# A change to a kernel

A Trainium2 kernel in raw Bass. Each change is traced through the code before it is run; then its result is given, and at the end why.

## The inputs

The reference program's inputs, by name, type and shape:

~~~text
x: float32 [32, 32, 512]
itok_B_0_15: int32 [32]
itok_B_0_23: int32 [32]
itok_B_0_7: int32 [32]
itok_B_8_3872: int32 [32]
L0_cond_weights: float32 [16, 32, 32]
L1_cond_W: float32 [512, 512]
L1_cond_b: float32 [512]
L1_cond_lora_As: float32 [32, 512, 16]
L1_cond_lora_Bs: float32 [32, 16, 512]
L2_cond_W: float32 [512, 512]
L2_cond_Wr: float32 [8, 512]
L2_cond_A: float32 [8, 16, 512]
L2_cond_B: float32 [8, 512, 16]
L3_cond_log_dt: float32 [32]
L3_cond_C: float32 [32, 64, 2]
L3_cond_log_A_real: float32 [32, 64]
L3_cond_A_imag: float32 [32, 64]
L3_cond_D: float32 [32]
~~~

## The kernel

This version passes the check below. Parts that the changes do not touch are left out, as marked.

~~~python
import math
from contextlib import ExitStack
import numpy as np
import concourse.bass as bass
from concourse import mybir
F32 = mybir.dt.float32
F16 = mybir.dt.float16
I32 = mybir.dt.int32
U32 = mybir.dt.uint32
ALU = mybir.AluOpType
ACT = mybir.ActivationFunctionType
P = 128
WARM = 20
GATHER = 8
WS = 64.0
PARTS_USED = [(0, 0), (1, 0), (0, 1)]
TWO_PI = 2.0 * math.pi
PI_DOWN = 3.1415925
def cut(value, bits):
    m, e = math.frexp(value)
    return math.ldexp(math.floor(math.ldexp(m, bits)), e - bits)
PI_HI = cut(TWO_PI, 12)
PI_LO = TWO_PI - PI_HI
LN2_HI = cut(math.log(2.0), 12)
LN2_LO = math.log(2.0) - LN2_HI
EXP_TERMS = 7
def cond_resid_kernel(nc, x, cond, slot, lang, length, W0, W1, b1, lora_A, lora_B,
                      W2, Wr, A2, B2, log_dt, C, log_A_real, A_imag, D, out):
    NB, NH, T = x.shape
    KC = T // P
    R = lora_A.shape[2]
    E = Wr.shape[0]
    N = A_imag.shape[1]
    NTOK = NB * NH
    G0 = P // NH
    NG0 = NB // G0
    GA = P // R
    NGA = NB // GA
    TA = GA * NH
    NT = NTOK // P
    HT = P // NB
    HALF = NTOK // 2
    LB = 32
    LA = T // LB
    NL = LB + LA
    NTAB = NH * NL
    AW = E * R + E
    CUT = 5 * T // 8
    KPAD = T + P
    assert 2 * N == P and E * R == P and T == KC * P and E == 8
    kern_dram = nc.dram_tensor("conv_kernels", [NH * 2, KPAD], F16)
    with ExitStack() as ctx:
        def sb(name, shape, dt=F32):
            return ctx.enter_context(nc.sbuf_tensor(name, shape, dt))
        def sem(name):
            return ctx.enter_context(nc.semaphore(name))
# ... lines 57 to 66 left out
        slot_bc = sb("slot_bc", [P, NB], I32)
        cond_own = sb("cond_own", [P, NG0, G0])
        slot_own = sb("slot_own", [P, NGA, GA])
        cond_sum = sb("cond_sum", [P, NG0])
        slot_sum = sb("slot_sum", [P, NGA])
        lane = sb("lane", [P, 1], I32)
        lane_mod = sb("lane_mod", [P, 2], I32)
        w0_index = sb("w0_index", [P, NG0], U32)
        lb_index = sb("lb_index", [P, NGA], U32)
        half_pi = sb("half_pi", [P, 1])
        conv_mask = sb("conv_mask", [P, T])
        steps_i = conv_mask[:, :].bitcast(I32)
        lang_bias = sb("lang_bias", [P, E])
        bias_sb = sb("bias_sb", [P, KC])
        x_sb = sb("x_sb", [P, NG0, T])
        w0_blocks = sb("w0_blocks", [P, NG0, NH])
        w0_diag = sb("w0_diag", [P, NG0, P])
        gh16 = sb("gh16", [P, 2, NT, P], F16)
        w1t = sb("w1t", [P, 2, KC, T], F16)
        w2t = sb("w2t", [P, 2, KC, T], F16)
        awt = sb("awt", [P, 2, KC, AW], F16)
# ... lines 88 to 90 left out
        xt16 = sb("xt16", [P, 2, KC, NTOK], F16)
        lora_h = sb("lora_h", [P, NGA, P])
        lora_h16 = sb("lora_h16", [P, 2, NGA, TA], F16)
        x2_sb = sb("x2_sb", [P, 2, NH, NB // 2])
        x2t16 = sb("x2t16", [P, 2, KC, NH, NB], F16)
# ... lines 96 to 105 left out
        def table(i):
            return toep_flat[:, i * NTAB:(i + 1) * NTAB].rearrange("p (h l) -> p h l", h=NH)
# ... lines 108 to 119 left out
        early = w2t[:, :, :, :].rearrange("p c k o -> p (c k o)").bitcast(F32)
        x_flat = x_sb[:, :, :].rearrange("p g t -> p (g t)")
        a2_nat = x_flat[:, 0:T]
        wr_nat = x_flat[0:E, T:2 * T]
        b2_nat = x_flat[:, 2 * T:3 * T].rearrange("p (k e r) -> p k e r", k=KC, e=E)
        zcat = b2t[0:NH, :, :].rearrange("h c o -> h (c o)").bitcast(F32).rearrange("h (i c n) -> h i c n", i=4, c=2)
        SLOTS = 21
        small = early[0:NH, 0:SLOTS * (N + 1)].rearrange("h (i n) -> h i n", i=SLOTS)
        S0 = SLOTS * (N + 1)
        small_i = early[0:NH, S0:S0 + 3 * (N + 1)].bitcast(I32).rearrange("h (i n) -> h i n", i=3)
        S0 += 3 * (N + 1)
        b1_nat = early[0:KC, S0:S0 + P]
        sC = sb("sC", [NH, N, 2])
        sX = sb("sX", [NH, N + 1])
        sAi = sb("sAi", [NH, N])
        zt = sb("zt", [P, 4, NH])
        D_row = sb("D_row", [LA, NH])
        logit = sb("logit", [P, NT, E])
        top_v = sb("top_v", [P, NT, 8])
        top_i = sb("top_i", [P, NT, 8], U32)
        top_f = sb("top_f", [P, NT, 2])
        gdiff = sb("gdiff", [P, NT])
        gexp = sb("gexp", [P, NT])
        gsum = sb("gsum", [P, NT])
        grec = sb("grec", [P, NT])
        gw = sb("gw", [P, NT, 2])
        onehot = sb("onehot", [P, NT, 2, E])
        gates = sb("gates", [P, NT, E])
        gated_h = w0_diag
        conv_out = x2_sb[:, :, :, :].rearrange("p s h b -> p s (h b)")
        bank = [ctx.enter_context(nc.psum_tensor(f"bank{i}", [P, 512], F32)) for i in range(8)]
        full = [sem(f"psum_full{i}") for i in range(8)]
        free = [sem(f"psum_free{i}") for i in range(8)]
        unit = {}
        used = [0] * 8
        def add_unit(key, b):
            unit[key] = (b, used[b])
            used[b] += 1
        for k in range(KC):
            add_unit(("w1t", k), k)
        for g in range(NG0):
            add_unit(("l0", g), (4 + g) % 8)
        add_unit(("z", 0), 4)
        for m in range(KC):
            add_unit(("l1", (m, 0)), m)
        add_unit(("l1", (0, 1)), 6)
        for i in range(NGA // 2):
            add_unit(("la", i), 4 + i)
        add_unit(("l1", (1, 1)), 7)
        add_unit(("w2t", 0), 5)
        add_unit(("w2t", 1), 4)
        add_unit(("l1", (2, 1)), 0)
        add_unit(("z", 1), 6)
        add_unit(("a2t", 0), 1)
        add_unit(("wrt", 0), 2)
        add_unit(("l1", (3, 1)), 3)
        add_unit(("k", 0), 0)
        add_unit(("k", 1), 4)
        add_unit(("w2t", 2), 6)
        add_unit(("w2t", 3), 1)
        add_unit(("b2t", 0), 2)
        l1_order = [(m, n) for n in range(2) for m in range(KC)]
        for i in range(NT // 2):
            add_unit(("aw", i), (7, 6, 4, 5)[i])
        for t in range(NT):
            add_unit(("l2", t), (0, 3, 1, 2)[t % 4])
            add_unit(("x3t", t), 6)
            add_unit(("conv", t), 4 + t % 2)
        for i in range(NT // 2):
            add_unit(("gt", i), 7)
        turn_step = [1] + [2 * i for i in range(1, NT // 2)]
        def ps(key):
            return bank[unit[key][0]]
        def claim(eng, key):
            b, n = unit[key]
            if n:
                eng.wait_ge(free[b], n)
        def await_unit(eng, key):
            b, n = unit[key]
            eng.wait_ge(full[b], n + 1)
        def await_read(eng, key):
            b, n = unit[key]
            eng.wait_ge(free[b], n + 1)
        def full_of(key):
            return full[unit[key][0]]
        def free_of(key):
            return free[unit[key][0]]
        ids_in = sem("ids_in")
        cond_in = sem("cond_in")
        slot_in = sem("slot_in")
        x_in = [sem(f"x_in{g}") for g in range(NG0)]
        w1_in = sem("w1_in")
        w2_in = sem("w2_in")
        a2_in = sem("a2_in")
        b1_in = sem("b1_in")
        b2_in = sem("b2_in")
        bias_ready = sem("bias_ready")
        s4_in = sem("s4_in")
        c_in = sem("c_in")
        d_in = sem("d_in")
        la_in = [sem(f"la_in{j}") for j in range(NGA)]
        w0_in = [sem(f"w0_in{g}") for g in range(NG0)]
        lb_in = [sem(f"lb_in{j}") for j in range(NGA)]
        lane_ready = sem("lane_ready")
        steps_ready = sem("steps_ready")
        w0_index_ready = sem("w0_index_ready")
        lb_index_ready = sem("lb_index_ready")
        lora_zeroed = sem("lora_zeroed")
        ids_ready = sem("ids_ready")
        consts = sem("consts")
        pool_chain = sem("pool_chain")
        chain = sem("dve_chain")
        eye_added1 = sem("eye_added1")
        eye_added2 = sem("eye_added2")
        w0_zeroed = sem("w0_zeroed")
        w0_ready = sem("w0_ready")
        w1t_hi = sem("w1t_hi")
        w1t_ready = sem("w1t_ready")
        half_angle = sem("half_angle")
        half_trig = sem("half_trig")
        rates_ready = sem("rates_ready")
        z_ready = sem("z_ready")
        x1_hi = sem("x1_hi")
        x1_ready = sem("x1_ready")
        la_scaled = sem("la_scaled")
        la_hi = sem("la_hi")
        la_ready = sem("la_ready")
        lb_scaled = sem("lb_scaled")
        lb_hi = sem("lb_hi")
        lb_ready = sem("lb_ready")
        half_mask_ready = sem("half_mask_ready")
        lh_hi = sem("lh_hi")
        lh_ready = sem("lh_ready")
        decay_ready = sem("decay_ready")
        mag_ready = sem("mag_ready")
        angle_ready = sem("angle_ready")
        trig_ready = sem("trig_ready")
        pq_ready = sem("pq_ready")
# ... lines 258 to 282 left out
        def out_rows(t, c0, c1):
            return bass.AP(out.tensor, t * HT * T + c0, [[T, HT], [NH * T, NB], [1, c1 - c0]])
        @block.sync
        def _(sp):
            sp.dma_start(cond_bc[:, :], bass.AP(cond.tensor, 0, [[0, P], [1, NB]])).then_inc(cond_in, 16)
            sp.dma_start(slot_bc[:, :], bass.AP(slot.tensor, 0, [[0, P], [1, NB]])).then_inc(slot_in, 16)
            def load_x(g):
                sp.dma_start(x_sb[:, g, :], x[g * G0:(g + 1) * G0].rearrange("b c t -> (b c) t")).then_inc(x_in[g], 16)
            sp.dma_start(w1_nat[:, :, :], W1.rearrange("(k p) i -> p k i", p=P)).then_inc(w1_in, 16)
            for g in range(NG0 // 2):
                load_x(g)
            sp.wait_ge(slot_in, 16)
            for b0 in range(0, NB, GATHER):
                regs = [sp.alloc_register(f"slot{b0 + i}") for i in range(GATHER)]
                sp.load(regs, slot_bc[0:1, b0:b0 + GATHER])
                for i, reg in enumerate(regs):
                    row = sp.snap(reg, min_val=0, max_val=lora_A.shape[0] - 1)
                    sp.dma_start(la_sb[:, b0 + i, :],
                                 lora_A[bass.ds(row, 1)].rearrange("s (p k) r -> p (s k r)", p=P)).then_inc(
                                     la_in[(b0 + i) // GA], 16)
                    for g in range(NG0 // 2, NG0)[2 * (b0 + i):2 * (b0 + i) + 2]:
                        load_x(g)
            for k in range(KC):
                await_unit(sp, ("w1t", k))
            sp.dma_start(w2_nat[:, :, :], W2.rearrange("(k p) i -> p k i", p=P)).then_inc(w2_in, 16)
            for g in range(NG0):
                await_unit(sp, ("l0", g))
            sp.dma_start(a2_nat, A2.rearrange("e r i -> (e r) i")).then_inc(a2_in, 16)
            sp.dma_start(wr_nat, Wr).then_inc(a2_in, 16)
            for k in range(KC):
                sp.dma_start(b2_nat[:, k], B2[:, k * P:(k + 1) * P, :].rearrange("e p r -> p e r")).then_inc(b2_in, 16)
            sp.dma_start(D_row[:, :], bass.AP(D.tensor, 0, [[0, LA], [1, NH]])).then_inc(d_in, 16)
            sp.dma_start(ids_i[:, 0:1], lang.rearrange("(b a) -> b a", a=1)).then_inc(ids_in, 16)
            sp.dma_start(ids_i[:, 1:2], length.rearrange("(b a) -> b a", a=1)).then_inc(ids_in, 16)
            sp.wait_ge(k_ready, 1)
            sp.dma_start(kern_rows[:, 0:T].rearrange("(h c) (a b) -> a (h c) b", c=2, b=LB),
                         k16[:, :, :, :].rearrange("a h c b -> a (h c) b")).then_inc(k_put, 16)
            sp.wait_ge(k_put, 16)
            sp.wait_ge(zeros_put, 16)
            for g in range(NT):
                rows = 2 * HT
                src = bass.AP(kern_rows.tensor, g * rows * KPAD, [[1, P], [KPAD, rows], [1, T]])
                sp.dma_start(toep[:, g * HT:(g + 1) * HT, :, :].rearrange("p h c t -> p (h c) t"),
                             src).then_inc(toep_in[g], 16)
            for t in range(NT - 1):
                sp.wait_ge(out_ready, t + 1)
                sp.dma_start(out_rows(t, 0, T), out_sb[:, t % 4, :]).then_inc(out_put[t % 4], 16)
            sp.wait_ge(last_ready, 1)
            sp.dma_start(out_rows(NT - 1, 0, CUT), out_sb[:, (NT - 1) % 4, 0:CUT]).then_inc(out_put[4], 16)
            for i in range(4):
                sp.wait_ge(out_put[i], 16 * len(range(i, NT - 1, 4)))
            sp.wait_ge(out_put[4], 16 * 2)
        @block.gpsimd
        def _(pool):
            count = [0]
            def link(ins):
                count[0] += 1
                ins.then_inc(pool_chain, 1)
                pool.wait_ge(pool_chain, count[0])
            nc.gpsimd.iota(lane[:, :], pattern=[[0, 1]], base=0, channel_multiplier=1).then_inc(lane_ready, 1)
            for mask, blocks, rows, value in ((w0_mask, G0, NH, 1.0), (lora_mask, GA, R, 2.0 / WS)):
# ... lines 344 to 346 left out
                nc.gpsimd.affine_select(out=mask[:, :], in_=mask[:, :], compare_op=ALU.is_ge, fill=0.0,
                                        base=rows - 1, pattern=[[rows, blocks]],
                                        channel_multiplier=-1).then_inc(consts, 1)
            link(nc.gpsimd.memset(ident[:, :], 0.0))
            nc.gpsimd.affine_select(out=ident[:, :], in_=ident[:, :], compare_op=ALU.not_equal, fill=1.0, base=0,
                                    pattern=[[-1, P]], channel_multiplier=1).then_inc(consts, 1)
            W0_rows = W0.rearrange("s c d -> (s c) d")
            pool.wait_ge(w0_index_ready, 1)
            for g in range(NG0):
                pool.indirect_dma_start(out=w0_blocks[:, g, :], out_offset=None, in_=W0_rows,
                                        in_offset=bass.IndirectOffsetOnAxis(w0_index[:, g:g + 1], 0)).then_inc(w0_in[g], 16)
# ... lines 358 to 366 left out
            pool.wait_ge(steps_ready, 3)
            await_read(pool, ("z", 0))
            nc.gpsimd.tensor_tensor(tab_th, zt[:, 1, :].unsqueeze(2).to_broadcast([P, NH, NL]),
                                    powers[:, :].unsqueeze(1).to_broadcast([P, NH, NL]), ALU.mult).then_inc(decay_ready, 1)
            nc.gpsimd.tensor_tensor(tab_mag, zt[:, 0, :].unsqueeze(2).to_broadcast([P, NH, NL]),
                                    powers[:, :].unsqueeze(1).to_broadcast([P, NH, NL]), ALU.mult).then_inc(decay_ready, 1)
            def la_low(j):
                pool.wait_ge(la_hi, j + 1)
                B = slice(j * GA, (j + 1) * GA)
                nc.gpsimd.tensor_tensor(la16[:, 1, :, B], la_sb[:, B, :].rearrange("p b (k r) -> p k b r", k=KC),
                                        la16[:, 0, :, B], ALU.subtract).then_inc(la_ready, 1)
            la_low(0)
            nc.gpsimd.iota(steps_i, pattern=[[1, T]], base=0, channel_multiplier=0).then_inc(steps_ready, 1)
            link(nc.gpsimd.memset(zeros16[:, :], 0.0))
            pool.dma_start(kern_rows[:, T:], zeros16[:, :]).then_inc(zeros_put, 16)
            for j in range(1, NGA):
                la_low(j)
            for j in range(NGA):
                pool.wait_ge(lb_hi, j + 1)
                nc.gpsimd.tensor_tensor(lb16[:, 1, j, :], lb_sb[:, j, :], lb16[:, 0, j, :],
                                        ALU.subtract).then_inc(lb_ready, 1)
            pool.wait_ge(w2_in, 16)
            for k in range(KC):
                d = w2_nat[:, k, k * P:(k + 1) * P]
                nc.gpsimd.tensor_tensor(d, d, ident[:, :], ALU.add).then_inc(eye_added2, 1)
            for i, (m, n) in enumerate(l1_order[:-1]):
                pool.wait_ge(x2_hi, i + 1)
                dst = x2t16[:, :, m, :, n * (NB // 2):(n + 1) * (NB // 2)]
                nc.gpsimd.tensor_tensor(dst[:, 1], x2_sb[:, i % 2], dst[:, 0], ALU.subtract).then_inc(x2_ready, 1)
            pool.wait_ge(d_in, 16)
            link(nc.gpsimd.tensor_scalar(D_row[:, :], D_row[:, :], ident[0:LA, LA - 1:LA], WS, ALU.mult, ALU.mult))
            await_read(pool, ("k", 0))
            await_read(pool, ("k", 1))
            nc.gpsimd.tensor_tensor(k64[:, :, LB - 1], k64[:, :, LB - 1], D_row[:, :], ALU.add).then_inc(d_added, 1)
            pool.wait_ge(k_hi, 1)
            nc.gpsimd.tensor_tensor(k16[:, :, 1, :], k64[:, :, :], k16[:, :, 0, :], ALU.subtract).then_inc(k_ready, 1)
            for t in range(NT):
                c = slice(0, T)
                if t < NT - 1:
                    await_read(pool, ("conv", t))
                else:
                    pool.wait_ge(last_masked, 1)
                    c = slice(CUT, T)
                if t >= 4:
                    pool.wait_ge(out_put[t % 4], 16 * (t // 4))
                nc.gpsimd.tensor_tensor(out_sb[:, t % 4, c], conv_out[:, t % 2, c], x_sb[:, t, c],
                                        ALU.add).then_inc(out_ready, 1)
        @block.scalar
        def _(act):
            act.dma_start(sX[:, 0:N], log_A_real).then_inc(s4_in, 16)
            act.dma_start(sX[:, N:N + 1], log_dt.rearrange("(h a) -> h a", a=1)).then_inc(s4_in, 16)
            act.dma_start(sAi[:, :], A_imag).then_inc(s4_in, 16)
            act.dma_start(sC[:, :, :], C).then_inc(c_in, 16)
            act.dma_start(b1_nat, b1.rearrange("(k p) -> k p", p=P)).then_inc(b1_in, 16)
            for k in range(KC):
                await_unit(act, ("w1t", k))
                nc.scalar.activation(w1t[:, 0, k, :], ps(("w1t", k))[:, :], ACT.Copy, scale=WS).then_inc(w1t_hi, 1)
            def x1_high(g):
                await_unit(act, ("l0", g))
                nc.scalar.activation(xt16[:, 0, :, g * P:(g + 1) * P],
                                     ps(("l0", g))[:, :].rearrange("p (k n) -> p k n", k=KC), ACT.Copy).then_inc(x1_hi, 1)
            for g in range(NG0):
                x1_high(g)
            def la_high(j):
                act.wait_ge(la_in[j], 16 * GA)
                B = slice(j * GA, (j + 1) * GA)
                nc.scalar.activation(la_sb[:, B, :], la_sb[:, B, :], ACT.Copy, scale=WS).then_inc(la_scaled, 1)
                act.wait_ge(la_scaled, j + 1)
                nc.scalar.activation(la16[:, 0, :, B], la_sb[:, B, :].rearrange("p b (k r) -> p k b r", k=KC),
                                     ACT.Copy).then_inc(la_hi, 1)
            def lb_high(j):
                act.wait_ge(lb_in[j], 16)
                nc.scalar.activation(lb_sb[:, j, :], lb_sb[:, j, :], ACT.Copy, scale=WS).then_inc(lb_scaled, 1)
                act.wait_ge(lb_scaled, j + 1)
                nc.scalar.activation(lb16[:, 0, j, :], lb_sb[:, j, :], ACT.Copy).then_inc(lb_hi, 1)
            la_high(0)
            for j in range(NGA):
                lb_high(j)
            act.wait_ge(decay_ready, 2)
            nc.scalar.activation(tab_mag, tab_mag, ACT.Exp).then_inc(mag_ready, 1)
            la_high(1)
            act.wait_ge(half_angle, 2)
            nc.scalar.activation(small[:, 10, 0:N], small[:, 8, 0:N], ACT.Sin).then_inc(half_trig, 1)
            nc.scalar.activation(small[:, 11, 0:N], small[:, 9, 0:N], ACT.Sin).then_inc(half_trig, 1)
            la_high(2)
            la_high(3)
            act.wait_ge(angle_ready, 2)
            nc.scalar.activation(trig_b[0:N], tab_abs[0:N, :, 0:LB], ACT.Sin, bias=half_pi[0:N, :],
                                 scale=-1.0).then_inc(trig_ready, 1)
            nc.scalar.activation(trig_b[N:P], tab_th[N:P, :, 0:LB], ACT.Sin).then_inc(trig_ready, 1)
            nc.scalar.activation(cos_a, tab_abs[:, :, LB:NL], ACT.Sin, bias=half_pi[:, :],
                                 scale=-1.0).then_inc(trig_ready, 1)
            nc.scalar.activation(sin_a, tab_th[:, :, LB:NL], ACT.Sin).then_inc(trig_ready, 1)
            for i in range(NGA // 2):
                J = slice(2 * i, 2 * i + 2)
                await_read(act, ("la", i))
                for q in range(2):
                    rows = slice(q * N, (q + 1) * N)
                    ins = nc.scalar.activation(lora_h16[rows, 0, J, q * P:(q + 1) * P], lora_h[rows, J, :], ACT.Copy)
                ins.then_inc(lh_hi, 1)
            def w2t_high(k):
                await_unit(act, ("w2t", k))
                nc.scalar.activation(w2t[:, 0, k, :], ps(("w2t", k))[:, :], ACT.Copy, scale=WS).then_inc(w2_hi, 1)
            def a2_high():
                await_unit(act, ("a2t", 0))
                nc.scalar.activation(awt[:, 0, :, 0:P], ps(("a2t", 0))[:, :].rearrange("p (k n) -> p k n", k=KC),
                                     ACT.Copy, scale=WS).then_inc(a2_hi, 1)
                await_unit(act, ("wrt", 0))
                nc.scalar.activation(awt[:, 0, :, P:AW], ps(("wrt", 0))[:, 0:KC * E].rearrange("p (k n) -> p k n", k=KC),
                                     ACT.Copy, scale=WS).then_inc(a2_hi, 1)
            def b2_high():
                await_unit(act, ("b2t", 0))
                nc.scalar.activation(b2t[:, 0, :], ps(("b2t", 0))[:, :], ACT.Copy, scale=WS).then_inc(b2_hi, 1)
            act.wait_ge(bias_ready, 1)
            for i, (m, n) in enumerate(l1_order):
                await_unit(act, ("l1", (m, n)))
                if i >= 2:
                    act.wait_ge(x2_ready, i - 1)
                nc.scalar.activation(x2_sb[:, i % 2], ps(("l1", (m, n)))[:, :].rearrange("p (b h) -> p h b", h=NH),
                                     ACT.Identity, bias=bias_sb[:, m:m + 1],
                                     scale=1.0 / WS).then_inc(free_of(("l1", (m, n))), 1)
                await_read(act, ("l1", (m, n)))
                nc.scalar.activation(x2t16[:, 0, m, :, n * (NB // 2):(n + 1) * (NB // 2)], x2_sb[:, i % 2],
                                     ACT.Copy).then_inc(x2_hi, 1)
# ... lines 491 to 499 left out
            HH = NH // 2
# ... lines 501 to 509 left out
            def gh_high(i):
                await_unit(act, ("gt", i))
                nc.scalar.activation(gh16[:, 0, 2 * i:2 * i + 2, :],
                                     ps(("gt", i))[:, 0:2 * P].rearrange("p (t n) -> p t n", t=2), ACT.Copy).then_inc(gt_hi, 1)
            def x3_sum(t):
                await_unit(act, ("l2", t))
                nc.scalar.activation(x_sb[:, t, :], ps(("l2", t))[:, :], ACT.Copy, scale=1.0 / WS).then_inc(free_of(("l2", t)), 1)
            def x3t_high(t):
                await_unit(act, ("x3t", t))
                nc.scalar.activation(xt16[:, 0, :, t * P:(t + 1) * P],
                                     ps(("x3t", t))[:, :].rearrange("p (k n) -> p k n", k=KC), ACT.Copy).then_inc(x3t_hi, 1)
# ... lines 521 to 530 left out
        def _(dve):
            count = [0]
            V = nc.vector
            def link(ins):
                count[0] += 1
                ins.then_inc(chain, 1)
                dve.wait_ge(chain, count[0])
            def exp_parts(src, w, slot0, islot, between=None):
                ki, p2 = small_i[:, islot, 0:w], small_i[:, islot + 1, 0:w]
                r, q = small[:, slot0, 0:w], small[:, slot0 + 1, 0:w]
                link(V.tensor_scalar(ki, src, 1.0 / math.log(2.0), None, ALU.mult))
                link(V.scalar_tensor_tensor(r, ki, -LN2_HI, src, ALU.mult, ALU.add))
                link(V.scalar_tensor_tensor(r, ki, -LN2_LO, r, ALU.mult, ALU.add))
                link(V.tensor_scalar(q, r, 1.0 / math.factorial(EXP_TERMS), None, ALU.mult))
                for n in range(EXP_TERMS - 1, 0, -1):
                    link(V.scalar_tensor_tensor(q, q, 1.0 / math.factorial(n), r, ALU.add, ALU.mult))
                if between:
                    between[0]()
                link(V.tensor_scalar(p2, ki, 127.0, 0.0, ALU.add, ALU.max))
                if between:
                    between[1]()
                link(V.tensor_scalar(p2, p2, 23, None, ALU.logical_shift_left))
                return q, p2.bitcast(F32)
            def reduce_angle(th, ki):
                link(V.tensor_scalar(ki, th, 1.0 / TWO_PI, None, ALU.mult))
                for part in (PI_HI, PI_LO):
                    link(V.scalar_tensor_tensor(th, ki, -part, th, ALU.mult, ALU.add))
                link(V.tensor_scalar(th, th, PI_DOWN, -PI_DOWN, ALU.min, ALU.max))
            V.memset(half_pi[:, :], math.pi / 2)
            V.memset(lora_h16[:, :, :, :], 0.0).then_inc(lora_zeroed, 1)
            V.memset(w0_diag[:, :, :], 0.0).then_inc(w0_zeroed, 1)
            dve.wait_ge(cond_in, 16)
            dve.wait_ge(consts, 1)
            link(V.tensor_tensor(cond_own[:, :, :], cond_bc[:, :].rearrange("p (g b) -> p g b", g=NG0),
                                 w0_mask[:, :].unsqueeze(1).to_broadcast([P, NG0, G0]), ALU.mult))
            link(V.reduce_sum(cond_sum[:, :], cond_own[:, :, :], axis=mybir.AxisListType.X))
            dve.wait_ge(lane_ready, 1)
            link(V.tensor_scalar(lane_mod[:, 0:1], lane[:, :], NH - 1, None, ALU.bitwise_and))
            link(V.tensor_scalar(lane_mod[:, 1:2], lane[:, :], R - 1, None, ALU.bitwise_and))
            V.scalar_tensor_tensor(w0_index[:, :], cond_sum[:, :], float(NH), lane_mod[:, 0:1].to_broadcast([P, NG0]),
                                   ALU.mult, ALU.add).then_inc(w0_index_ready, 1)
            dve.wait_ge(slot_in, 16)
            dve.wait_ge(consts, 2)
            link(V.tensor_tensor(slot_own[:, :, :], slot_bc[:, :].rearrange("p (g b) -> p g b", g=NGA),
                                 lora_mask[:, :].unsqueeze(1).to_broadcast([P, NGA, GA]), ALU.mult))
            link(V.reduce_sum(slot_sum[:, :], slot_own[:, :, :], axis=mybir.AxisListType.X))
            V.scalar_tensor_tensor(lb_index[:, :], slot_sum[:, :], R * WS / 2.0, lane_mod[:, 1:2].to_broadcast([P, NGA]),
                                   ALU.mult, ALU.add).then_inc(lb_index_ready, 1)
            V.tensor_tensor(half_mask[:, :], lora_mask[:, 0:G0], lora_mask[:, G0:GA], ALU.add).then_inc(half_mask_ready, 1)
            def w0_blocks_of(g0, g1):
                for g in range(g0, g1):
                    dve.wait_ge(w0_in[g], 16)
                for b in range(G0):
                    own = slice(b * NH, (b + 1) * NH)
                    ins = V.tensor_tensor(w0_diag[own, g0:g1, own], w0_blocks[own, g0:g1, :],
                                          ident[own, own].unsqueeze(1).to_broadcast([NH, g1 - g0, NH]), ALU.add)
                ins.then_inc(w0_ready, g1 - g0)
            def w1_eye():
                dve.wait_ge(w1_in, 16)
                for k in range(KC):
                    d = w1_nat[:, k, k * P:(k + 1) * P]
                    V.tensor_tensor(d, d, ident[:, :], ALU.add).then_inc(eye_added1, 1)
            def w1t_low(k):
                dve.wait_ge(w1t_hi, k + 1)
                V.scalar_tensor_tensor(w1t[:, 1, k, :], ps(("w1t", k))[:, :], WS, w1t[:, 0, k, :],
                                       ALU.mult, ALU.subtract).then_inc(free_of(("w1t", k)), 1)
            def x1_low(g):
                dve.wait_ge(x1_hi, g + 1)
                V.tensor_tensor(xt16[:, 1, :, g * P:(g + 1) * P], ps(("l0", g))[:, :].rearrange("p (k n) -> p k n", k=KC),
                                xt16[:, 0, :, g * P:(g + 1) * P], ALU.subtract).then_inc(free_of(("l0", g)), 1)
            dve.wait_ge(s4_in, 16 * 3)
            dve.wait_ge(consts, 3)
            dve.wait_ge(w0_zeroed, 1)
            q, p2 = exp_parts(sX[:, :], N + 1, 0, 0, between=(w1_eye, lambda: w0_blocks_of(0, 1)))
            w0_blocks_of(1, 2)
            rates = small[:, 2, :]
            link(V.scalar_tensor_tensor(rates, q, 1.0, p2, ALU.add, ALU.mult))
            rate, dt = small[:, 2, 0:N], small[:, 2, N:N + 1]
            dre, dim = small[:, 3, 0:N], small[:, 4, 0:N]
            V.tensor_scalar(dre, rate, dt, -1.0, ALU.mult, ALU.mult).then_inc(rates_ready, 1)
            V.tensor_scalar(dim, sAi[:, :], dt, None, ALU.mult).then_inc(rates_ready, 1)
            dve.wait_ge(rates_ready, 2)
            for half in range(2):
                V.tensor_copy(zcat[:, 0, half, :], dre).then_inc(z_ready, 1)
                V.tensor_copy(zcat[:, 1, half, :], dim).then_inc(z_ready, 1)
            w0_blocks_of(2, 4)
            w1t_low(0)
            w1t_low(1)
            w0_blocks_of(4, 6)
            x1_low(0)
            w1t_low(2)
            w1t_low(3)
            w0_blocks_of(6, 7)
            x1_low(1)
            w0_blocks_of(7, 8)
            x1_low(2)
            x1_low(3)
            await_unit(dve, ("z", 0))
            V.tensor_copy(zt[:, 0:2, :].rearrange("p a h -> p (a h)"), ps(("z", 0))[:, 0:2 * NH]).then_inc(free_of(("z", 0)), 1)
            V.tensor_copy(bias_sb[:, :], ps(("z", 0))[:, 2 * NH:2 * NH + KC]).then_inc(bias_ready, 1)
            for g in range(4, NG0):
                x1_low(g)
            ha, hc = small[:, 8, 0:N], small[:, 9, 0:N]
            link(V.tensor_scalar(ha, dim, 0.5, None, ALU.mult))
            reduce_angle(ha, small_i[:, 2, 0:N])
            link(V.tensor_scalar(hc, ha, -1.0, None, ALU.mult))
            link(V.tensor_tensor(hc, hc, ha, ALU.min))
            V.tensor_scalar(hc, hc, math.pi / 2, None, ALU.add).then_inc(half_angle, 2)
            dve.wait_ge(decay_ready, 1)
            reduce_angle(tab_th, tab_ki)
            V.scalar_tensor_tensor(tab_abs, tab_th, -1.0, tab_th, ALU.mult, ALU.max).then_inc(angle_ready, 2)
            q, p2 = exp_parts(dre, N, 5, 0)
            em1, e1 = small[:, 7, 0:N], small[:, 12, 0:N]
            link(V.tensor_scalar(e1, p2, -1.0, None, ALU.add))
            link(V.tensor_tensor(em1, q, p2, ALU.mult))
            link(V.tensor_tensor(em1, em1, e1, ALU.add))
            link(V.tensor_scalar(e1, em1, 1.0, None, ALU.add))
            dve.wait_ge(half_trig, 2)
            sn, cs = small[:, 10, 0:N], small[:, 11, 0:N]
            t0, t1, t2, er, ei = (small[:, i, 0:N] for i in (13, 14, 15, 16, 17))
            fr, fi, inv = (small[:, i, 0:N] for i in (18, 19, 20))
            link(V.tensor_tensor(t0, sn, sn, ALU.mult))
            link(V.tensor_tensor(t0, t0, e1, ALU.mult))
            link(V.scalar_tensor_tensor(er, t0, -2.0, em1, ALU.mult, ALU.add))
            link(V.tensor_tensor(t1, sn, cs, ALU.mult))
            link(V.scalar_tensor_tensor(ei, t1, 2.0, e1, ALU.mult, ALU.mult))
            dve.wait_ge(half_mask_ready, 1)
            dve.wait_ge(lora_zeroed, 1)
            def lora_masked(i):
                await_unit(dve, ("la", i))
                J = slice(2 * i, 2 * i + 2)
                V.tensor_tensor(lora_h[:, J, :].rearrange("p j (b h) -> p j b h", b=G0),
                                ps(("la", i))[:, 0:2 * P].rearrange("p (j b h) -> p j b h", j=2, b=G0),
                                half_mask[:, :].unsqueeze(1).unsqueeze(3).to_broadcast([P, 2, G0, NH]),
                                ALU.mult).then_inc(free_of(("la", i)), 1)
            def lora_low(i):
                dve.wait_ge(lh_hi, i + 1)
                J = slice(2 * i, 2 * i + 2)
                for q in range(2):
                    rows, own = slice(q * N, (q + 1) * N), slice(q * P, (q + 1) * P)
                    ins = V.tensor_tensor(lora_h16[rows, 1, J, own], lora_h[rows, J, :], lora_h16[rows, 0, J, own],
                                          ALU.subtract)
                ins.then_inc(lh_ready, 1)
# ... lines 674 to 677 left out
            link(V.tensor_tensor(t0, rate, rate, ALU.mult))
            link(V.tensor_tensor(t1, sAi[:, :], sAi[:, :], ALU.mult))
            link(V.tensor_tensor(t0, t0, t1, ALU.add))
            link(V.reciprocal(inv, t0))
            link(V.scalar_tensor_tensor(t0, er, -1.0, rate, ALU.mult, ALU.mult))
            link(V.tensor_tensor(t1, ei, sAi[:, :], ALU.mult))
            link(V.tensor_tensor(fr, t0, t1, ALU.add))
            link(V.scalar_tensor_tensor(t0, ei, -1.0, rate, ALU.mult, ALU.mult))
            link(V.tensor_tensor(t1, er, sAi[:, :], ALU.mult))
            link(V.tensor_tensor(fi, t0, t1, ALU.subtract))
            link(V.scalar_tensor_tensor(fr, fr, 2.0, inv, ALU.mult, ALU.mult))
# ... lines 689 to 711 left out
            V.tensor_copy(zt[:, 2:4, :].rearrange("p a h -> p (a h)"), ps(("z", 1))[:, 0:2 * NH]).then_inc(free_of(("z", 1)), 1)
            await_read(dve, ("z", 1))
            link(V.tensor_tensor(cos_a, cos_a,
                                 zt[:, 2, :].unsqueeze(2).to_broadcast([P, NH, LA]), ALU.mult))
# ... lines 716 to 719 left out
            def w2t_low(k):
                dve.wait_ge(w2_hi, k + 1)
                V.scalar_tensor_tensor(w2t[:, 1, k, :], ps(("w2t", k))[:, :], WS, w2t[:, 0, k, :],
                                       ALU.mult, ALU.subtract).then_inc(free_of(("w2t", k)), 1)
# ... lines 724 to 740 left out
            def logits(t):
                await_unit(dve, ("aw", t // 2))
                at = (t % 2) * AW
                link(V.scalar_tensor_tensor(logit[:, t, :], ps(("aw", t // 2))[:, at + P:at + AW], 1.0 / WS,
                                            lang_bias[:, :], ALU.mult, ALU.add))
                link(V.max(top_v[:, t, :], logit[:, t, :]))
                link(V.max_index(top_i[:, t, :], top_v[:, t, :], logit[:, t, :]))
            for s in range(2):
                S = slice(s * 4, s * 4 + 4)
# ... lines 750 to 769 left out
            def gh_low(i):
                dve.wait_ge(gt_hi, i + 1)
                V.tensor_tensor(gh16[:, 1, 2 * i:2 * i + 2, :], ps(("gt", i))[:, 0:2 * P].rearrange("p (t n) -> p t n", t=2),
                                gh16[:, 0, 2 * i:2 * i + 2, :], ALU.subtract).then_inc(free_of(("gt", i)), 1)
            def x3t_low(t):
                dve.wait_ge(x3t_hi, t + 1)
                V.tensor_tensor(xt16[:, 1, :, t * P:(t + 1) * P], ps(("x3t", t))[:, :].rearrange("p (k n) -> p k n", k=KC),
                                xt16[:, 0, :, t * P:(t + 1) * P], ALU.subtract).then_inc(free_of(("x3t", t)), 1)
            def mask_conv(t):
                await_unit(dve, ("conv", t))
                if t >= 2:
                    dve.wait_ge(out_ready, t - 1)
                if t < NT - 1:
                    V.tensor_tensor(conv_out[:, t % 2, :], ps(("conv", t))[:, T - 1::-1], conv_mask[:, :],
                                    ALU.mult).then_inc(free_of(("conv", t)), 1)
                else:
                    V.tensor_tensor(conv_out[:, t % 2, CUT:T], ps(("conv", t))[:, T - 1 - CUT::-1], conv_mask[:, CUT:T],
                                    ALU.mult).then_inc(last_masked, 1)
                    V.tensor_tensor(conv_out[:, t % 2, 0:CUT], ps(("conv", t))[:, T - 1:T - 1 - CUT:-1],
                                    conv_mask[:, 0:CUT], ALU.mult).then_inc(free_of(("conv", t)), 1)
            for i in range(1, NT + 3):
                if i in turn_step:
                    gh_low(turn_step.index(i))
                if 2 <= i < NT + 2:
                    x3t_low(i - 2)
                if i >= 3:
                    mask_conv(i - 3)
            t = NT - 1
            await_read(dve, ("conv", t))
            dve.wait_ge(out_put[t % 4], 16 * (t // 4))
            V.tensor_tensor(out_sb[:, t % 4, 0:CUT], conv_out[:, t % 2, 0:CUT], x_sb[:, t, 0:CUT],
                            ALU.add).then_inc(last_ready, 1)
        @block.tensor
        def _(pe):
            mm = nc.tensor.matmul
            def transposes(key, sources, width, rows=P):
                claim(pe, key)
                for i, src in enumerate(sources):
                    last = nc.tensor.transpose(ps(key)[:, i * width:(i + 1) * width], src, ident[0:rows, 0:rows])
                last.then_inc(full_of(key), 1)
            pe.wait_ge(lora_zeroed, 1)
            for _ in range(WARM):
                mm(bank[3][:, :], lora_h16[:, 0, 0, 0:P], lora_h16[:, 0, 0:2, :].rearrange("p j n -> p (j n)"),
                   start=True, stop=True)
            pe.wait_ge(eye_added1, KC)
            for k in range(KC):
                transposes(("w1t", k), [w1_nat[:, m, k:T:KC] for m in range(KC)], P)
            for g in range(NG0):
                pe.wait_ge(w0_ready, g + 1)
                pe.wait_ge(x_in[g], 16)
                claim(pe, ("l0", g))
                for k in range(KC):
                    last = mm(ps(("l0", g))[:, k * P:(k + 1) * P], x_sb[:, g, k:T:KC], w0_diag[:, g, :],
                              start=True, stop=True)
                last.then_inc(full_of(("l0", g)), 1)
                if g == NG0 - 3:
                    pe.wait_ge(z_ready, 4)
                    pe.wait_ge(b1_in, 16)
                    claim(pe, ("z", 0))
                    nc.tensor.transpose(ps(("z", 0))[:, 2 * NH:2 * NH + KC], b1_nat, ident[0:KC, 0:KC])
                    transposes(("z", 0), [zcat[:, i].rearrange("h c n -> h (c n)") for i in range(2)], NH, NH)
            def product(dst, pairs, first=True, final=True):
                n = len(pairs) * len(PARTS_USED)
                i = 0
                for lhs, rhs in pairs:
                    for a, b in PARTS_USED:
                        last = mm(dst, lhs(a), rhs(b), start=first and i == 0, stop=final and i == n - 1)
                        i += 1
                return last
            def l1_main(m, n):
                key = ("l1", (m, n))
                claim(pe, key)
                M = slice(m * P, (m + 1) * P)
                for k in range(KC):
                    if (m, n) == (0, 0):
                        await_read(pe, ("w1t", k))
                    product(ps(key)[:, :], [(lambda a: w1t[:, a, k, M], lambda b: xt16[:, b, k, n * HALF:(n + 1) * HALF])],
                            first=(k == 0), final=False)
            def l1_lora(m, n):
                key = ("l1", (m, n))
                M = slice(m * P, (m + 1) * P)
                per = HALF // TA
                for j in range(n * per, (n + 1) * per):
                    pe.wait_ge(lb_ready, j + 1)
                    pe.wait_ge(lh_ready, j // 2 + 1)
                    c = (j - n * per) * TA
                    pairs = [(lambda a: lb16[:, a, j, M], lambda b: lora_h16[:, b, j, :])]
                    last = product(ps(key)[:, c:c + TA], pairs, first=False, final=(j == (n + 1) * per - 1))
                last.then_inc(full_of(key), 1)
            for g in range(NG0 // 2):
                await_read(pe, ("l0", g))
            for m in range(KC):
                l1_main(m, 0)
            l1_main(0, 1)
            for j in range(NGA):
                key = ("la", j // 2)
                pe.wait_ge(la_ready, j + 1)
                if j % 2 == 0:
                    claim(pe, key)
                c = (j % 2) * P
                for g in range(2 * j, 2 * j + 2):
                    await_read(pe, ("l0", g))
                for k in range(KC):
                    for n, (a, b) in enumerate(PARTS_USED):
                        for q in range(2):
                            b0 = j * GA + q * G0
                            last = mm(ps(key)[q * N:(q + 1) * N, c:c + P],
                                      la16[:, a, k, b0:b0 + G0, :].rearrange("p b r -> p (b r)"),
                                      xt16[:, b, k, b0 * NH:b0 * NH + P], start=(k == 0 and n == 0),
                                      stop=(k == KC - 1 and n == 2))
                if j % 2 == 1:
                    last.then_inc(full_of(key), 1)
            l1_main(1, 1)
            for m in range(KC):
                l1_lora(m, 0)
            l1_lora(0, 1)
            l1_lora(1, 1)
            pe.wait_ge(eye_added2, KC)
            for k in range(2):
                transposes(("w2t", k), [w2_nat[:, m, k * P:(k + 1) * P] for m in range(KC)], P)
            l1_main(2, 1)
            l1_lora(2, 1)
            pe.wait_ge(z_ready, 5)
            transposes(("z", 1), [zcat[:, i].rearrange("h c n -> h (c n)") for i in range(2, 4)], NH, NH)
            pe.wait_ge(a2_in, 32)
            transposes(("a2t", 0), [a2_nat[:, k * P:(k + 1) * P] for k in range(KC)], P)
            transposes(("wrt", 0), [wr_nat[:, k * P:(k + 1) * P] for k in range(KC)], E, E)
            l1_main(3, 1)
            l1_lora(3, 1)
            for k in range(2, KC):
                transposes(("w2t", k), [w2_nat[:, m, k * P:(k + 1) * P] for m in range(KC)], P)
            pe.wait_ge(b2_in, 16 * KC)
            transposes(("b2t", 0), [b2_nat[:, k].rearrange("p e r -> p (e r)") for k in range(KC)], P)
            pe.wait_ge(pq_ready, 2)
            for s in range(2):
                claim(pe, ("k", s))
                for h in range(NH // 2):
                    hh = s * (NH // 2) + h
                    last = mm(ps(("k", s))[0:LA, h * LB:(h + 1) * LB], cos_a[:, hh, :], trig_b[:, hh, :],
                              start=True, stop=True)
                last.then_inc(full_of(("k", s)), 1)
            def x2_part(a, k, t):
                return x2t16[:, a, k, t * HT:(t + 1) * HT, :].rearrange("p h b -> p (h b)")
            def down(t):
# ... lines 914 to 917 left out
                for k in range(KC):
# ... lines 919 to 922 left out
                    last = product(ps(key)[:, at:at + AW],
                                   [(lambda a: x2_part(a, k, t), lambda b: awt[:, b, k, :])],
                                   first=(k == 0), final=(k == KC - 1))
                if t % 2 == 1:
                    last.then_inc(full_of(key), 1)
            def main2(t):
                key = ("l2", t)
                claim(pe, key)
                product(ps(key)[:, :], [(lambda a, k=k: x2_part(a, k, t), lambda b, k=k: w2t[:, b, k, :])
                                        for k in range(KC)], final=False)
            def turn_gated(i):
                claim(pe, ("gt", i))
                await_read(pe, ("aw", i))
                transposes(("gt", i), [gated_h[:, 2 * i + n, :] for n in range(2)], P)
            def up(t):
                await_read(pe, ("gt", t // 2))
                product(ps(("l2", t))[:, :], [(lambda a: gh16[:, a, t, :], lambda b: b2t[:, b, :])],
                        first=False).then_inc(full_of(("l2", t)), 1)
            def turn3(t):
                await_read(pe, ("l2", t))
                transposes(("x3t", t), [x_sb[:, t, k * P:(k + 1) * P] for k in range(KC)], P)
            def conv(t):
                key = ("conv", t)
                claim(pe, key)
                await_read(pe, ("x3t", t))
                pe.wait_ge(toep_in[t], 16)
                for k in range(KC):
                    for n, (a, b) in enumerate(PARTS_USED):
                        for h in range(HT):
                            rows = slice(h * NB, (h + 1) * NB)
                            last = mm(ps(key)[rows, 0:T - k * P], xt16[:, a, k, t * P + h * NB:t * P + (h + 1) * NB],
                                      toep[:, t * HT + h, b, k * P:T], start=(k == 0 and n == 0),
                                      stop=(k == KC - 1 and n == 2))
                last.then_inc(full_of(key), 1)
            for key in [("a2t", 0), ("wrt", 0)]:
                await_read(pe, key)
            for t in range(NT // 2):
                down(t)
            for key in [("w2t", k) for k in range(KC)] + [("b2t", 0)]:
                await_read(pe, key)
            main2(0)
            for t in range(NT // 2, NT):
# ... lines 965 to 977 left out
_INS = ['x', 'itok_B_0_15', 'itok_B_0_23', 'itok_B_0_7', 'itok_B_8_3872', 'L0_cond_weights', 'L1_cond_W', 'L1_cond_b',
        'L1_cond_lora_As', 'L1_cond_lora_Bs', 'L2_cond_W', 'L2_cond_Wr', 'L2_cond_A', 'L2_cond_B', 'L3_cond_log_dt',
        'L3_cond_C', 'L3_cond_log_A_real', 'L3_cond_A_imag', 'L3_cond_D']
def kernel(**inputs):
# ... lines 982 to 987 left out
    for name in _INS:
        a = _np.ascontiguousarray(inputs[name])
        arrays[f"in_{name}_dram"] = a
        args.append(nc.dram_tensor(f"in_{name}_dram", a.shape, _mybir.dt.from_np(a.dtype), kind="ExternalInput").ap())
    shape = arrays["in_x_dram"].shape
    args.append(nc.dram_tensor("out_0_dram", shape, _mybir.dt.float32, kind="ExternalOutput").ap())
# ... lines 994 to 997 left out
~~~

## The check

Each version is built for the chip and then run in the instruction-level simulator with its race detector on. The run must end, and the outputs must be finite and agree with the reference within bounds. A version can fail by a data race, a semaphore race, a deadlock, NaN or inf, wrong values, a read of memory that it has not written, or a refusal by the build. The simulator fills memory that was never written with NaN and refuses most reads of bytes that still belong to an earlier tile.

## Change 1, to the kernel above

~~~diff
--- before.py
+++ after.py
@@ -156,10 +156,10 @@
             unit[key] = (b, used[b])
             used[b] += 1
         for k in range(KC):
-            add_unit(("w1t", k), k)
+            add_unit(("w1t", k), 4 + k)
         for g in range(NG0):
-            add_unit(("l0", g), (4 + g) % 8)
-        add_unit(("z", 0), 4)
+            add_unit(("l0", g), g)
+        add_unit(("z", 0), 3)
         for m in range(KC):
             add_unit(("l1", (m, 0)), m)
         add_unit(("l1", (0, 1)), 6)
@@ -215,6 +215,7 @@
         b2_in = sem("b2_in")
         bias_ready = sem("bias_ready")
         s4_in = sem("s4_in")
+        ai_in = sem("ai_in")
         c_in = sem("c_in")
         d_in = sem("d_in")
         la_in = [sem(f"la_in{j}") for j in range(NGA)]
@@ -415,7 +416,7 @@
         def _(act):
             act.dma_start(sX[:, 0:N], log_A_real).then_inc(s4_in, 16)
             act.dma_start(sX[:, N:N + 1], log_dt.rearrange("(h a) -> h a", a=1)).then_inc(s4_in, 16)
-            act.dma_start(sAi[:, :], A_imag).then_inc(s4_in, 16)
+            act.dma_start(sAi[:, :], A_imag).then_inc(ai_in, 16)
             act.dma_start(sC[:, :, :], C).then_inc(c_in, 16)
             act.dma_start(b1_nat, b1.rearrange("(k p) -> k p", p=P)).then_inc(b1_in, 16)
             for k in range(KC):
@@ -598,14 +599,19 @@
                 dve.wait_ge(x1_hi, g + 1)
                 V.tensor_tensor(xt16[:, 1, :, g * P:(g + 1) * P], ps(("l0", g))[:, :].rearrange("p (k n) -> p k n", k=KC),
                                 xt16[:, 0, :, g * P:(g + 1) * P], ALU.subtract).then_inc(free_of(("l0", g)), 1)
-            dve.wait_ge(s4_in, 16 * 3)
-            dve.wait_ge(consts, 3)
-            dve.wait_ge(w0_zeroed, 1)
-            q, p2 = exp_parts(sX[:, :], N + 1, 0, 0, between=(w1_eye, lambda: w0_blocks_of(0, 1)))
-            w0_blocks_of(1, 2)
+            dve.wait_ge(s4_in, 16 * 2)
+            q, p2 = exp_parts(sX[:, :], N + 1, 0, 0)
             rates = small[:, 2, :]
             link(V.scalar_tensor_tensor(rates, q, 1.0, p2, ALU.add, ALU.mult))
             rate, dt = small[:, 2, 0:N], small[:, 2, N:N + 1]
+            dve.wait_ge(consts, 3)
+            dve.wait_ge(w0_zeroed, 1)
+            w1_eye()
+            w0_blocks_of(0, 1)
+            w0_blocks_of(1, 2)
+            w0_blocks_of(2, 4)
+            w1t_low(0)
+            dve.wait_ge(ai_in, 16)
             dre, dim = small[:, 3, 0:N], small[:, 4, 0:N]
             V.tensor_scalar(dre, rate, dt, -1.0, ALU.mult, ALU.mult).then_inc(rates_ready, 1)
             V.tensor_scalar(dim, sAi[:, :], dt, None, ALU.mult).then_inc(rates_ready, 1)
@@ -613,21 +619,18 @@
             for half in range(2):
                 V.tensor_copy(zcat[:, 0, half, :], dre).then_inc(z_ready, 1)
                 V.tensor_copy(zcat[:, 1, half, :], dim).then_inc(z_ready, 1)
-            w0_blocks_of(2, 4)
-            w1t_low(0)
+            w0_blocks_of(4, 6)
             w1t_low(1)
-            w0_blocks_of(4, 6)
             x1_low(0)
             w1t_low(2)
+            w0_blocks_of(6, 8)
             w1t_low(3)
-            w0_blocks_of(6, 7)
             x1_low(1)
-            w0_blocks_of(7, 8)
             x1_low(2)
             x1_low(3)
             await_unit(dve, ("z", 0))
+            V.tensor_copy(bias_sb[:, :], ps(("z", 0))[:, 2 * NH:2 * NH + KC]).then_inc(bias_ready, 1)
             V.tensor_copy(zt[:, 0:2, :].rearrange("p a h -> p (a h)"), ps(("z", 0))[:, 0:2 * NH]).then_inc(free_of(("z", 0)), 1)
-            V.tensor_copy(bias_sb[:, :], ps(("z", 0))[:, 2 * NH:2 * NH + KC]).then_inc(bias_ready, 1)
             for g in range(4, NG0):
                 x1_low(g)
             ha, hc = small[:, 8, 0:N], small[:, 9, 0:N]
@@ -809,7 +812,7 @@
                 last.then_inc(full_of(key), 1)
             pe.wait_ge(lora_zeroed, 1)
             for _ in range(WARM):
-                mm(bank[3][:, :], lora_h16[:, 0, 0, 0:P], lora_h16[:, 0, 0:2, :].rearrange("p j n -> p (j n)"),
+                mm(bank[0][:, :], lora_h16[:, 0, 0, 0:P], lora_h16[:, 0, 0:2, :].rearrange("p j n -> p (j n)"),
                    start=True, stop=True)
             pe.wait_ge(eye_added1, KC)
             for k in range(KC):
~~~

### Trace

**Step 1. The diff, hunk by hunk.**
- Unit table: `("w1t", k)` moves to bank 4+k, `("l0", g)` to bank g, `("z", 0)` to bank 3. The `full`/`free` counts of later units on every bank shift.
- New semaphore `ai_in`.
- ACT: the `sAi` DMA increments `ai_in` instead of `s4_in`.
- DVE: the wait on `s4_in` becomes 32. `exp_parts` runs without `between`. The `consts`/`w0_zeroed` waits, `w1_eye`, `w0_blocks_of(0..4)` and `w1t_low(0)` now follow `rates`, then comes a wait on `ai_in`.
- DVE: remaining `w0_blocks_of`, `w1t_low` and `x1_low` calls are reordered, (6,7) and (7,8) merge into (6,8), and the `bias_sb` copy precedes the `zt` copy.
- PE: warm-up matmuls write bank 0 instead of bank 3.

**Step 2. Sizes.** `half_mask` adds `lora_mask[:, 0:G0]` and `[:, G0:GA]`. With 2N = 128, E = 8 and R = 16, GA = 8, so G0 = 4 and NH = 32. The block calls end at 8, so NG0 = 8, NB = 32, NTOK = 1024, HALF = 512 and NGA = 4. One l1 output of 512 columns fills a bank, and `add_unit` places four w1t units, so KC = 4 and T = 512.

**Step 3. The new bank sequences.**
- Bank 0: l0 0, l1(0,0). Bank 1: l0 1, l1(1,0). Bank 2: l0 2, l1(2,0).
- Bank 3: l0 3, z 0, l1(3,0).
- Bank 4: w1t 0, l0 4, la 0. Bank 5: w1t 1, l0 5, la 1.
- Bank 6: w1t 2, l0 6, l1(0,1). Bank 7: w1t 3, l0 7, l1(1,1).

PE issues them in that order on each bank: the z pair comes after g = 5, later than l0 3. So the index matches the increments of `full`.

**Step 4. Can the early PE/DVE/ACT chain close a cycle?**
- PE waits for `eye_added1` 4, which `w1_eye` gives before DVE needs anything from PE. `w1t_low(0)` needs `w1t_hi` 1, from PE's first transposes.
- l0 0..3 have use 0, so `claim` waits for nothing; `w0_ready` reaches 4 before `w1t_low(0)`.
- l0 4 needs `free[4] >= 1` (`w1t_low(0)`) and `w0_ready` 5. l0 5 needs `w1t_low(1)` and `w0_ready` 6, both from DVE before `x1_low(0)`.
- z 0 needs `free[3] >= 1`, from `x1_low(3)`, which stands before `await_unit(dve, ("z", 0))`. That call needs `x1_hi` 4, so only l0 3.
- l0 6 and l0 7 need `w1t_low(2)`, `w1t_low(3)` and `w0_ready` 8, all earlier on DVE.

No cycle arises here.

**Step 5. Does `exp_parts` lose an operand by moving ahead of `consts` 3 and `w0_zeroed`?** It reads `sX` and writes `small` and `small_i`; `ident` and `w0_diag` do not occur in it. The two DMAs into `sX` still count on `s4_in`, and 2 × 16 = 32 means both landed in full. `w1_eye` and `w0_blocks_of`, which do read `ident` and `w0_diag`, stand after both moved waits. `dim` reads `sAi` after `dve.wait_ge(ai_in, 16)`. `rates` sits in slot 2, which none of the calls between touches. Closed.

**Step 6. The merged `w0_blocks_of(6, 8)`.** It waits for `w0_in[6]` and `w0_in[7]`, and the last of four ops adds 2 to `w0_ready`: 6 becomes 8. The (2,4) call has the same form.

**Step 7. The z 0 copies and bank 3.** `bias_sb` reads columns 64..67 first; then `zt` reads 0..63 and adds to `free[3]`, making it 2. The Trainium skill's PSUM page calls the VectorE queue strict FIFO, so the increment on the second copy comes after the bias read, and l1(3,0) with `claim` at 2 follows both. Pool's `await_read(pool, ("z", 0))` waits for `free[3] >= 2`, which only the `zt` copy completes. This order is safe.

**Step 8. Warm-up in bank 0.** The next writer is l0 0, on PE as well, with `start=True`. The skill's TensorE page has matmuls start and complete in program order. Nobody reads bank 0 before `full[0]` is 1, and the warm-up matmuls increment nothing.

**Step 9. What orders the l1 operands?** PE waits `for g in range(NG0 // 2): await_read(pe, ("l0", g))`, groups 0..3, then runs `l1_main(m, 0)` for m = 0..3, then `l1_main(0, 1)`. The n = 0 half reads `xt16[:, b, k, 0:512]`, groups 0..3, which those waits cover; the w1t parts are covered by `await_read(pe, ("w1t", k))` in (0,0).

`l1_main(0, 1)` reads `xt16[:, b, k, 512:1024]`, groups 4..7. No `await_read` for groups 4..7 precedes it. Those for 6 and 7 come in the `la` loop at j = 3, later on PE. What used to hold it back?

**Step 10. The old claims.** Before the change l0 4..7 sat in banks 0..3, use 1, and l1(0..3, 0) in the same banks, use 2. So each `claim` waited for `free[m] >= 2`, that is `x1_low(4 + m)`. By `l1_main(0, 1)` all four upper groups were complete through bank reuse alone.

**Step 11. The new claims.** l1(0..2, 0) now wait for `free[0..2] >= 1`, which is `x1_low(0..2)`. l1(3,0) waits for `free[3] >= 2`: `x1_low(3)` and the `zt` copy, and DVE issues that copy before `for g in range(4, NG0): x1_low(g)`. None of these covers an upper group.

`l1_main(0, 1)` claims bank 6 at use 2, so it waits for `free[6] >= 2`: `w1t_low(2)` and `x1_low(6)`. DVE runs `x1_low(4)`, (5), (6) in order, so groups 4, 5 and 6 are written, both parts: `x1_low(6)` waited for `x1_hi` 7, counting ACT's groups 0..6.

Group 7 stays. `x1_high(7)` on ACT writes `xt16[:, 0, :, 896:1024]` and adds the eighth `x1_hi`; `x1_low(7)` on DVE writes `xt16[:, 1, :, 896:1024]` and adds to `free[7]`. PE's first wait on `free[7] >= 2` is the `la` loop at j = 3 (or the claim of l1(1,1) after it), past `l1_main(0, 1)`.

**Step 12. Does another path order group 7?** PE itself produced l0 7 and signalled `full[7]`, but nothing came back from ACT or DVE for that group. The `z` and `w1t` waits are all met by earlier DVE instructions. So PE's reads of columns 896..1023 by `l1_main(0, 1)` are unordered with the ACT and DVE writes of those columns.

**Step 13. Remaining places.** In the `la` loop each j awaits groups 2j and 2j+1 before use; la 0 claims `free[4] >= 2` and la 1 `free[5] >= 2`, matching the two earlier units on those banks. `l1_main(1, 1)` follows the j = 3 waits and is ordered. Later units keep their relative order per bank.

**Step 14. Weighing.** The missing order in step 11 needs no special schedule to be present: no semaphore path joins the group 7 writes to the read. Whether the values are stale depends on timing, since four l1 mains run in between, so NaN or wrong values are only possible, while a race detector meets the unordered SBUF access whatever the timing, unless another error, such as the refusal of a read of memory not yet written, ends the run first. The forecast is a data race on `xt16`, group 7, at `l1_main(0, 1)`.

Verdict before the run: it fails with a data race (chance of passing: 4 in 100).

### Result

The version failed with a data race.

~~~text
RaceCondition: Single-core race (core 0)
READ(xt16) without proper synchronization with prior op WRITE(xt16) which is Activation instruction #17, but this READ is only synchronized with Activation instructions through #16.
Prior Instruction I-508 : ACT Activation wait:S[psum_full7]>=2 out=[dt.float16@xt16_set+896:[[8192, 128], [1024, 4], [1, 128]]] in=[dt.float32@bank7_set:[[512, 128], [1, 512]], 0, 1, 0] func=ActivationFunctionType.Copy  update:S[x1_hi]++1
Current Instruction I-1255 :  PE Matmult wait:S[psum_free6]>=2 out=[dt.float32@bank6_set:[[512, 128], [1, 512]]] in=[dt.float16@xt16_set+512:[[8192, 128], [1, 512]], dt.float16@w1t_set:[[4096, 128], [1, 128]]] start_tensor_calc=True stop_tensor_calc=False tile_size=(128, 128) tile_position=(0, 0) 
~~~

## Trying a fix

Step 11 found this fault. The message's `Activation instruction #17` is `x1_high(7)`: it waits `psum_full7` >= 2 and writes `xt16` from 896. The matmul I-1255 is `l1_main(0, 1)`: it reads 512 columns from 512 behind only `psum_free6` >= 2. A repair can supply `await_read` for group 7.

~~~diff
--- before.py
+++ after.py
@@ -864,4 +864,6 @@
             for m in range(KC):
                 l1_main(m, 0)
+            for g in range(NG0 // 2, NG0):
+                await_read(pe, ("l0", g))
             l1_main(0, 1)
             for j in range(NGA):
~~~

The new waits need `free[4]` to `free[7]` at 2. Each `x1_low` adds its increment after waiting for `x1_hi`, so both parts of groups 4 to 7 are ordered before the read. DVE and ACT need only l0 and z 0 units for this, all issued earlier on PE, so no cycle appears. No count changes. The risk left is a hidden fault in left-out lines, such as another wait on `s4_in`; it weighs little. Chance of passing: 91 in 100.

The patched version passed the check.

The patched version passed, so the message's race is gone; it was not run on a chip. The patch cures the fault. Only the wait for group 7 adds order, since the claim at `free[6] >= 2` already covers groups 4 to 6. It gives up starting `l1_main(0, 1)` before `x1_low(7)`. Moving that call after the `la` loop is another place, not run. The forecast's "need only l0 and z 0 units" is false: `w1t` units are needed too.

## Why change 1 failed

The rule is that a matmul on PE needs a semaphore path from every ACT and DVE write of the SBUF columns that it reads; a `claim` orders only what came before the increments that it counts. The loop over `range(NG0 // 2)` never awaited the upper groups. Before the change, bank reuse in banks 0 to 3 did that in its place.

A chip is exposed too: the Trainium skill's architecture page says engines run in parallel and only semaphores order them. Whether stale data would appear is not run.

The trace in hindsight. The forecast was right. Steps 9 to 11 decided it: the missing wait, the lost protection through banks 0 to 3, and the cover that stops at group 6. Step 12 also counts DVE's `x1_low(7)` write as unordered; the message names only the ACT write, and the code supports the other. The patched version waits for both. The counts in steps 3, 4, 10 and 11 agree with the code on recount. Step 1 is false in one clause: the counts of later units shift only on banks 0 to 2 and 5 to 7, since on banks 3 and 4 two units precede them before and after the change. Nothing later in the trace used that clause. Step 5 is false in one clause too: `w1_eye` and `w0_blocks_of` read `ident`, but neither reads `w0_diag`, which `w0_blocks_of` only writes. The wait on `w0_zeroed` still gives the order of that write after the memset, so the conclusion of the step stands.

To carry over. When PSUM units are moved to other banks, list for each `claim` which reads its old wait also covered, and check that the SBUF data those reads produced is still awaited, directly or through another wait, before the first later matmul that reads it.
